# A change to a kernel

A Trainium2 kernel in raw Bass. Each change is traced through the code before it is run; then its result is given, and at the end why.

## The inputs

From the reference program:

~~~python
kernel_name = 'mk_prb_d1_jaxref_r8_ab6775'
_drawn_inputs = setup_inputs
def setup_inputs(seed: int=0):
    np.random.seed(seed)
    _w = jnp.asarray
    def _L0_attn_setup():
        import jax, jax.numpy as jnp
        import numpy as np
        NUM_HEADS = 16
        PAD_ID = 0.0
        key = jax.random.key(seed)
        ks = jax.random.split(key, 9)
        B, T, C = (2, 256, 128)
        x = jax.random.normal(ks[0], (B, T, C), dtype=jnp.float32)
        lim = (6.0 / (C + C)) ** 0.5
        def w(k):
            return jax.random.uniform(k, (C, C), dtype=jnp.float32, minval=-lim, maxval=lim)
        def b(k):
            return jax.random.uniform(k, (C,), dtype=jnp.float32)
        return {'x': x, 'wq_w': w(ks[1]), 'wq_b': b(ks[2]), 'wk_w': w(ks[3]), 'wk_b': b(ks[4]), 'wv_w': w(ks[5]), 'wv_b': b(ks[6]), 'wo_w': w(ks[7]), 'wo_b': b(ks[8])}
    _L0_attn_in = _L0_attn_setup()
    def _L0_ffn_setup():
        import jax, jax.numpy as jnp
        import numpy as np
        N_EXP = 8
        TOP_K = 2
        CAPACITY_FACTOR = 1.25
        key = jax.random.key(seed)
        ks = jax.random.split(key, 5)
        B, T, D = (4, 128, 128)
        H = 4 * D
        E = N_EXP
        x = jax.random.normal(ks[0], (B, T, D), jnp.float32)
        gate_w = jax.random.normal(ks[1], (D, E), jnp.float32) * 0.02
        c_fc = jax.random.normal(ks[2], (E, D, H), jnp.float32) * 0.02
        fc_bias = jnp.zeros((E, 1, H), jnp.float32)
        c_proj = jax.random.normal(ks[3], (E, H, D), jnp.float32) * 0.02
        proj_bias = jnp.zeros((E, 1, D), jnp.float32)
        return dict(x=x, gate_w=gate_w, c_fc=c_fc, fc_bias=fc_bias, c_proj=c_proj, proj_bias=proj_bias)
    _L0_ffn_in = _L0_ffn_setup()
    _d = {'L0_attn_x': _L0_attn_in['x'], 'L0_attn_wq_w': _L0_attn_in['wq_w'], 'L0_attn_wq_b': _L0_attn_in['wq_b'], 'L0_attn_wk_w': _L0_attn_in['wk_w'], 'L0_attn_wk_b': _L0_attn_in['wk_b'], 'L0_attn_wv_w': _L0_attn_in['wv_w'], 'L0_attn_wv_b': _L0_attn_in['wv_b'], 'L0_attn_wo_w': _L0_attn_in['wo_w'], 'L0_attn_wo_b': _L0_attn_in['wo_b'], 'L0_ffn_gate_w': _L0_ffn_in['gate_w'], 'L0_ffn_c_fc': _L0_ffn_in['c_fc'], 'L0_ffn_fc_bias': _L0_ffn_in['fc_bias'], 'L0_ffn_c_proj': _L0_ffn_in['c_proj'], 'L0_ffn_proj_bias': _L0_ffn_in['proj_bias']}
    _x0 = _d['L0_attn_x']
    _d['L0_attn_x'] = jax.random.normal(jax.random.fold_in(jax.random.key(seed), 1), (8, 512, 128), dtype=_x0.dtype)
    del _x0
    return _d
def setup_inputs(seed=0):
    import zlib
    import numpy as np
    out = dict(_drawn_inputs(seed))
    spreads = {'L0_ffn_fc_bias': (0.0, 0.625), 'L0_ffn_proj_bias': (0.0, 0.1)}
    factors = {'L0_attn_wk_b': 8.0}
    for name, (base, spread) in spreads.items():
        noise = np.random.default_rng([zlib.crc32(name.encode()), seed]).standard_normal(out[name].shape)
        drawn = base * np.exp(spread * noise) if base else spread * noise
        out[name] = jnp.asarray(drawn.astype(out[name].dtype))
    for name, factor in factors.items():
        out[name] = (out[name] * factor).astype(out[name].dtype)
    return out
~~~

## The kernel

This version passes the check below. Parts that the changes do not touch are left out, as marked.

~~~python
from contextlib import ExitStack
import concourse.bass as bass
from concourse import mybir
from concourse.alu_op_type import AluOpType as ALU
F32 = mybir.dt.float32
F32R = mybir.dt.float32r
I32 = mybir.dt.int32
ACT = mybir.ActivationFunctionType
AX = mybir.AxisListType
P = 128
B, T, C = 8, 512, 128
H, DH = 16, 8
E, TOPK = 8, 2
HID = 4 * C
N = B * T
CAP = int(1.25 * N * TOPK / E)
SLOTS = E * CAP
NT = N // P
TT = T // P
HC = HID // P
ST = CAP // P
SCALE = float(DH) ** -0.5
EPS = 1e-5
MASKED = -float(2 ** 100)
UH = 8
UNITS = H // UH
GROUPS = 2 * TT
GB = UNITS * GROUPS
LEAD = 7
TURNED_AT, PROJECTED_AT, MAXIMA_AT = 3, 5, 2
FILL_AT = (12, 15)
HALVES = 2 * UNITS
QUAD = 4
STRIP = P // QUAD
ROW_MASK = 3 * DH
ROW_MAX = STRIP - 2
NR_MAX, NR_EXP = ROW_MAX, STRIP
HI, LO = (1, 0), (0, 1)
ONES_AT, MASK_AT = 2 * DH + 1, 2 * DH
STACK = 2 * DH + 2
BIGSLOT = 4.0 * SLOTS
CH = [(0, 512), (512, 512), (1024, 256)]
NCH = len(CH)
KN = TOPK * NT
EXPERTS_AFTER = 3
N_CONST, N_LATER = 8, 3
WR_DMAS, LOAD_DMAS, MAX_DMAS = 2, 8, 4
ZERO_DMAS = 10
D_FIRST = (LEAD + 4) * 2
D_TURN = GB * 2 + 3
D_EXPERTS_FROM = D_FIRST + EXPERTS_AFTER * D_TURN + D_TURN - 1
GROUPS_BEFORE = (EXPERTS_AFTER + 1) * GB + 4
def early(g, first):
    return g in (GROUPS + 2, PROJECTED_AT + 1) or (g in (2, TURNED_AT + 1) and not first)
def heads(g, first):
    return (2, 3, 0, 1) if early(g, first) else (0, 1, 2, 3)
class Count:
    def __init__(self, since=0):
        self.count, self.since = 0, since
    def step(self, k=1):
        self.count += k
        self.since += k
    def value(self, k=0):
        return self.count + k
def x_filled(b, g):
    n = b * GB + g
    experts_before = E * HC * NCH if n >= GROUPS_BEFORE else 0
    attn_turned = (n - TURNED_AT - 1) // GB if n > TURNED_AT else 0
    return 1 + 4 * (n + 1) + (n + 4 - MAXIMA_AT) // 4 + attn_turned + experts_before
def maxima_taken(m):
    return x_filled(0, 4 * (m - 1) + MAXIMA_AT - 1) + 1 if m else 1
BETWEEN = [("rows", 0), ("rows", 1), ("rows", 2), ("results", 0), ("results", 1), ("results", 2)]
D_EXPERT = len(BETWEEN)
def rows_item(e, c):
    return D_EXPERTS_FROM + (NCH + (e - 1) * D_EXPERT + BETWEEN.index(("rows", c)) if e else c - 2)
def results_end(e):
    return D_EXPERTS_FROM + NCH + (e + 1) * D_EXPERT - (NCH if e == E - 1 else 0)
def build(nc, x, wq, wk, wv, gate, wo, bq, bk, bv, bo, c_fc, fcb, c_proj, pjb, ident_d, prefix_d, keys_d, tail_d, out):
    with ExitStack() as ctx:
        def sb(name, shape, dt=F32):
            return ctx.enter_context(nc.sbuf_tensor(name, shape, dt))
        def ps(name, shape=(P, 512)):
            return ctx.enter_context(nc.psum_tensor(name, list(shape), F32))
        def sem(name):
            return ctx.enter_context(nc.semaphore(name))
        stacks = nc.dram_tensor("stacks", [B, H, 2, STACK, T], F32, kind="Internal").ap()
        slot_x = nc.dram_tensor("slot_x", [SLOTS, C], F32, kind="Internal").ap()
        slot_y = nc.dram_tensor("slot_y", [SLOTS, C], F32, kind="Internal").ap()
# ... lines 89 to 91 left out
        ones_r = sb("ones_r", [P, P], F32R)
        ones = sb("ones", [P, P])
# ... lines 94 to 101 left out
        QK = [[sb(f"QK{u}{q}", [P, 2, T], F32R) for q in range(2)] for u in range(UNITS)]
        Q, K = ([[QK[u][q][:, w, :] for q in range(2)] for u in range(UNITS)] for w in range(2))
# ... lines 104 to 125 left out
        scan, rank = (wfc[q][:].rearrange("p (n e) -> p n e", e=E) for q in range(2))
        total = wpj[0][:].rearrange("p h c -> p (h c)").rearrange("p (n e) -> p n e", e=E)
# ... lines 128 to 132 left out
        unused = sb("unused", [P, 1])
# ... lines 134 to 138 left out
        kmax = sb("kmax", [P, NT])
        hot = sb("hot", [P, KN, E], F32R)
        keep = sb("keep", [P, KN])
        gap = sb("gap", [P, NT])
        prob = sb("prob", [P, KN])
# ... lines 144 to 177 left out
        s_gexp = sem("s_gexp")
        s_ranks = sem("s_ranks")
        s_scan = sem("s_scan")
        s_prob = sem("s_prob")
# ... lines 182 to 190 left out
        s_dd = sem("s_dd")
# ... lines 192 to 206 left out
        def rows(t, b, k=0, n=TT):
            return t[:, bass.ds(b * TT + k, n), :]
        def wait(eng, s, value):
            if value > 0:
                eng.wait_ge(s, value)
        def each_batch(step):
            for b in range(B):
                step(b, b % 2)
        def each_turn(turn):
            for b in range(B):
                turn(b, b == EXPERTS_AFTER, b == B - 1)
        def gathered(b, n):
            n += (b % 4) * TOPK * TT
            return xn_all[:, n, :] if b < 4 else hid_f[:, n * C:(n + 1) * C]
        block = ctx.enter_context(nc.Block())
        @block.sync
        def _(sp):
            def load_x(b):
                sp.dma_start(rows(acc, b), rows(x_v, b)).then_inc(s_xin[b], 16)
# ... lines 226 to 238 left out
            def write_stacks(b, q):
                sp.wait_ge(s_lo, b * 2 + 2)
                for w in range(2):
                    sp.dma_start(stacks[b, :, w, 0:2 * DH, :].rearrange("h (c s) t -> h c (s t)", s=2),
                                 parts[w, q].rearrange("p s t -> p (s t)")).then_inc(s_wr[b], 16)
            def load_quad(b, u, q):
                h0 = u * UH + QUAD * q
                if u == 0 and q == 0:
                    sp.wait_ge(s_wr[b], WR_DMAS * 16)
                    sp.wait_ge(s_wm[b % 2], b // 2 * 16 + 16)
                for h in range(QUAD):
                    at = STRIP * h
                    crossed = stacks[b, h0 + h, :, 0:2 * DH, :].rearrange("w r t -> r w t")
                    high = bass.AP(stacks.tensor, stacks[b, h0 + h, 0, HI[0], :].offset,
                                   [[2 * T, DH + 1], [(STACK + HI[1] - HI[0]) * T, 2], [1, T]])
                    sp.dma_start(QK[u][q][at:at + 2 * DH, :, :].bitcast(F32), crossed).then_inc(s_load[u][q], 16)
                    sp.dma_start(QK[u][q][at + 2 * DH:at + ROW_MASK + 1, :, :].bitcast(F32), high).then_inc(s_load[u][q], 16)
            def max_rows(u, q, m):
                sp.wait_ge(s_xd, maxima_taken(m))
                for h in range(QUAD):
                    at = STRIP * h + ROW_MAX
                    sp.dma_start(QK[u][q][at:at + 2, 0, :].bitcast(F32), nmT[q][2 * TT * h:2 * TT * (h + 1), :].bitcast(F32)
                                 ).then_inc(s_nq[q], 16)
# ... lines 262 to 274 left out
            def load_rows(e):
                sp.dma_start(xe[:], slot_x_v[e]).then_inc(s_xe, 16)
            def load_expert(e):
                q = e % 2
                sp.dma_start(wfc[q][:], c_fc[e]).then_inc(s_w[q], 16)
                sp.dma_start(wpj[q][:], c_pj_v[e]).then_inc(s_w[q], 16)
                sp.dma_start(fcb_s[q][:], fcb[e]).then_inc(s_w[q], 16)
                sp.dma_start(pjb_s[q][:], pjb[e].to_broadcast([P, C])).then_inc(s_w[q], 16)
            def experts():
                sp.wait_ge(s_dd, rows_item(0, NCH - 1) + 1)
                load_rows(1)
                for e in range(E):
                    if e + 2 < E:
                        sp.wait_ge(s_dd, rows_item(e + 1, NCH - 1) + 1)
                        load_rows(e + 2)
                    sp.wait_ge(s_dd, results_end(e))
                    sp.dma_start(slot_y_v[e], ye[:]).then_inc(s_slot, 16)
                    if e + 2 < E:
                        load_expert(e + 2)
            c_pj_v = c_proj.rearrange("e (h p) c -> e p h c", p=P)
            def turn(b, with_experts, last):
                m = b * HALVES + 2
                if last:
                    max_rows(1, 0, m)
                    max_rows(1, 1, m + 1)
                    return
                sp.wait_ge(s_x, x_filled(b, 3))
                load_quad(b + 1, 0, 0)
                max_rows(1, 0, m)
                sp.wait_ge(s_x, x_filled(b, 7))
                load_quad(b + 1, 0, 1)
                max_rows(1, 1, m + 1)
                sp.wait_ge(s_x, x_filled(b, 11))
                load_quad(b + 1, 1, 0)
                max_rows(0, 0, m + 2)
                if with_experts:
                    for q in range(2):
                        sp.wait_ge(s_put[q], KN // 2 * 16)
                    load_rows(0)
                    for e in range(2):
                        load_expert(e)
                sp.wait_ge(s_x, x_filled(b, 15))
                load_quad(b + 1, 1, 1)
                max_rows(0, 1, m + 3)
                if with_experts:
                    experts()
            def put_out(b):
                sp.dma_start(rows(out_v, b), rows(acc, b)).then_inc(s_out, 16)
# ... lines 323 to 328 left out
        def _(pool):
# ... lines 330 to 334 left out
            pool.wait_ge(s_later, N_LATER * 16)
            nc.gpsimd.memset(ones_r[:].bitcast(F32), 1.0)
            nc.gpsimd.tensor_copy(prefix_r[:], prefix[:]).then_inc(s_prefix, 1)
            def front(b, q):
                pool.wait_ge(s_xn, b + 1)
                pool.wait_ge(s_xT, b + 1)
                wait(pool, s_wm[q], b // 2 * 16)
                if b > 0:
                    add_bv(b - 1)
                nc.gpsimd.tensor_scalar(mrow[q][:], xT[q][0:1, :], 0.0, MASKED, ALU.is_equal, ALU.mult).then_inc(s_mask, 1)
                pool.wait_ge(s_mask, b + 1)
                pool.dma_start(stacks[bass.ds(b, 1), :, 1, MASK_AT, :], mrow[q][:, None, :].bitcast(F32).to_broadcast([1, H, T])
                               ).then_inc(s_wm[q], 16)
            def add_bv(b):
                pool.wait_ge(s_ve, b * 2 + 2)
                nc.gpsimd.tensor_tensor(rows(v_all, b), rows(v_all, b), bv_s[:, None, :].to_broadcast([P, TT, C]), ALU.add)
            each_batch(front)
            add_bv(B - 1)
# ... lines 353 to 359 left out
            def link(ins):
                ins.then_inc(s_slots, 1)
                steps[0] += 1
                pool.wait_ge(s_slots, steps[0])
            pool.wait_ge(s_ranks, 1)
            pool.wait_ge(s_scan, 1)
            flat = [t.rearrange("p n e -> p (n e)") for t in (scan[:], total[:], rank[:], hot[:].bitcast(F32))]
            link(nc.gpsimd.tensor_tensor(flat[0], flat[0], flat[1], ALU.subtract))
            link(nc.gpsimd.tensor_tensor(flat[2], flat[0], flat[2], ALU.add))
            nc.gpsimd.tensor_tensor(scan[:], hot[:].bitcast(F32), keys[:, None, E:2 * E].to_broadcast([P, KN, E]), ALU.mult)
            link(nc.gpsimd.tensor_tensor(flat[2], flat[2], flat[3], ALU.mult))
            for half in (4, 2, 1):
                nc.gpsimd.tensor_tensor(rank[:, :, 0:half], rank[:, :, 0:half], rank[:, :, half:2 * half], ALU.add)
                link(nc.gpsimd.tensor_tensor(scan[:, :, 0:half], scan[:, :, 0:half], scan[:, :, half:2 * half], ALU.add))
            r_at, r_base = rank[:, :, 0], scan[:, :, 0]
            link(nc.gpsimd.tensor_scalar(keep[:], r_at, float(CAP), None, ALU.is_lt))
            link(nc.gpsimd.tensor_tensor(slot_f[:], r_at, keep[:], ALU.mult))
            link(nc.gpsimd.tensor_tensor(slot_f[:], slot_f[:], r_base, ALU.add))
            nc.gpsimd.tensor_copy(get_i[:], slot_f[:])
            link(nc.gpsimd.tensor_scalar(put_f[:], keep[:], -BIGSLOT, BIGSLOT, ALU.mult, ALU.add))
            link(nc.gpsimd.tensor_tensor(put_f[:], put_f[:], slot_f[:], ALU.add))
            pool.wait_ge(s_prob, 1)
            nc.gpsimd.tensor_tensor(wgt[:], prob[:], keep[:], ALU.mult)
            link(nc.gpsimd.tensor_copy(put_i[:], put_f[:]))
            for b in range(B):
# ... lines 385 to 394 left out
            for k in range(TOPK):
                for n in range(NT):
                    col = k * NT + n
                    wait(pool, s_put[col % 2], col // 2 * 16)
                    pool.indirect_dma_start(slot_x, bass.IndirectOffsetOnAxis(ap=put_i[:, col:col + 1], axis=0),
                                            xn_all[:, n, :], None, bounds_check=SLOTS - 1, oob_is_err=False
                                            ).then_inc(s_put[col % 2], 16)
            for e in range(E):
# ... lines 403 to 405 left out
                nc.gpsimd.tensor_tensor(wfc_parts[q][0][:].rearrange(wide, c=P), wfc[q][:].rearrange(wide, c=P),
                                        ones[:, None, :].to_broadcast([P, HC, P]), ALU.mult).then_inc(s_split, 1)
                pool.wait_ge(s_split, e * 2 + 1)
                nc.gpsimd.tensor_tensor(wfc_parts[q][1][:], wfc[q][:], wfc_parts[q][0][:].bitcast(F32), ALU.subtract
                                        ).then_inc(s_split, 1)
            pool.wait_ge(s_slot, E * 16 + 16)
            for b in range(B):
                for k in range(TOPK):
                    for n in range(TT):
                        col = k * NT + b * TT + n
                        if k * TT + n >= 2:
                            pool.wait_ge(s_get[b][n % 2], (k * TT + n) // 2 * 16)
                        elif b > 0:
                            pool.wait_ge(s_get[b - 1][n % 2], TOPK * TT // 2 * 16)
                        pool.indirect_dma_start(gathered(b, k * TT + n), None, slot_y,
                                                bass.IndirectOffsetOnAxis(ap=get_i[:, col:col + 1], axis=0),
                                                bounds_check=SLOTS - 1, oob_is_err=False).then_inc(s_get[b][n % 2], 16)
        @block.scalar
        def _(act):
            def high(b, q):
                if b > 1:
                    act.wait_ge(s_wr[b - 2], WR_DMAS * 16)
                for w, bias in ((0, bq_s), (1, bk_s)):
                    act.wait_ge(s_qk, b * 2 + w + 1)
                    nc.scalar.activation(parts[w, q][:, HI[w], :].bitcast(F32R), bQK[w][:], ACT.Identity, bias=bias[:]
                                         ).then_inc(s_hi, 1)
            def values(b):
                for h in range(2):
                    act.wait_ge(s_vg, b * 2 + h + 1)
                    pv = bD[h][:, 0, 0:2 * (C + E)].rearrange("p (n c) -> p n c", n=2)
                    nc.scalar.copy(rows(v_all, b, 2 * h, 2), pv[:, :, 0:C])
                    nc.scalar.copy(rows(logit, b, 2 * h, 2), pv[:, :, C:C + E]).then_inc(s_ve, 1)
            def front(b, q):
                act.wait_ge(s_var, b + 1)
                if b == 0:
                    act.wait_ge(s_eps, 1)
                nc.scalar.activation(std[q][:], mv[q][:, :, 1], ACT.Sqrt, bias=eps[:]).then_inc(s_std, 1)
                if b > 0:
                    high(b - 1, 1 - q)
                    values(b - 1)
                act.wait_ge(s_tp, b + 1)
                wait(act, s_vg, (b - 1) * 2)
                wait(act, s_mask, b - 1)
                nc.scalar.copy(xT[q], bX[q][:]).then_inc(s_xT, 1)
# ... lines 450 to 452 left out
            act.wait_ge(s_gap, 1)
            nc.scalar.activation(gap[:], gap[:], ACT.Exp).then_inc(s_gexp, 1)
            act.wait_ge(s_rank, 1)
            nc.scalar.copy(rank[:].rearrange("p n e -> p (n e)"), bX[1][:])
            nc.scalar.copy(total[:].rearrange("p n e -> p (n e)"), bPV[:]).then_inc(s_ranks, 1)
            x = Count()
            def next_x():
                act.wait_ge(s_x, x.value(1))
                return bX[x.value() % 3]
            def taken(ins):
                ins.then_inc(s_xd, 1)
                x.step()
            def maxima(m, q):
                wait(act, s_nq[q], m // 2 * (MAX_DMAS * 16))
                taken(nc.scalar.copy(nmT[q][:], next_x()[0:QUAD * 2 * TT, 0:P]))
            def group(b, g, last=False, first=False):
                n = b * GB + g
                if g % 4 == MAXIMA_AT and not (last and g // 4 == 3):
                    maxima(b * HALVES + g // 4 + 1, (g // 4 + 1) % 2)
                if g == 1 and not first:
                    sums(b * UNITS - 1)
                if g == GROUPS + 1:
                    sums(b * UNITS)
                if g in FILL_AT and b < B - 1:
                    fill_v(b + 1, (FILL_AT.index(g),))
                wait(act, s_pv, n - 1)
                for h in heads(g, b == 0):
                    taken(nc.scalar.activation(probs[:, (g % 2) * 4 + h, :], next_x()[:], ACT.Exp, scale=SCALE))
                if g == TURNED_AT and not first:
                    take_attnT()
            def take_attnT():
                taken(nc.scalar.copy(attnT[:], next_x()[:]))
            def fill_v(b, halves):
                wait(act, s_pv, (b - 1) * GB)
                if b == 0:
                    act.wait_ge(s_fill, 6)
                va = v_aug[b % 2][:].rearrange("p j (u r) c -> p (j u) r c", u=UNITS)
                vs = rows(v_all, b).rearrange("p j (u r c) -> p (j u) r c", u=UNITS, c=DH)
                for q in halves:
                    nc.scalar.copy(va[:, :, 4 * q:4 * q + 4, DH * q:DH * (q + 1)], vs[:, :, 4 * q:4 * q + 4, :]
                                   ).then_inc(s_vaug, 1)
            def sums(unit):
                act.wait_ge(s_pv, (unit + 1) * GROUPS)
                nc.scalar.copy(pv_s[:], bPV[:]).then_inc(s_pvo, 1)
            def table(function):
                nc.scalar.activation(unused[:], eps[:], function)
            def experts():
                table(ACT.Gelu)
                for e in range(E):
                    q = e % 2
                    for hc in range(HC):
                        for c, (c0, w) in enumerate(CH):
                            taken(nc.scalar.activation(hid[:, hc, c0:c0 + w], next_x()[:, 0:w], ACT.Gelu,
                                                       bias=fcb_s[q][:, hc:hc + 1]))
                table(ACT.Exp)
            fill_v(0, (0, 1))
            maxima(0, 0)
            for g in range(4):
                group(0, g, first=True)
            def turn(b, with_experts, last):
                for g in range(4, GB):
                    group(b, g, last)
                if last:
                    sums(b * UNITS + 1)
                    take_attnT()
                    return
                for g in range(4):
                    group(b + 1, g)
                if with_experts:
                    experts()
            each_turn(turn)
        @block.vector
        def _(dve):
            chain = [0]
            def link(ins):
                ins.then_inc(s_chain, 1)
                chain[0] += 1
                dve.wait_ge(s_chain, chain[0])
            F = 2
            def moments(b, q):
                dve.wait_ge(s_xin[b], 16)
                for k in range(TT):
                    last = nc.vector.bn_stats(stats[q][:, k, :], rows(acc, b, k, 1).rearrange("p n c -> p (n c)"))
                last.then_inc(s_chain, 1)
                dve.wait_ge(s_chain, b * F + 1 if b == 0 else b * F)
                for k in range(TT):
                    last = nc.vector.bn_aggr(mv[q][:, k, :], stats[q][:, k, :])
                last.then_inc(s_var, 1)
            def norm(b, q):
                dve.wait_ge(s_std, b + 1)
                nc.vector.reciprocal(rstd[q][:], std[q][:]).then_inc(s_chain, 1)
                dve.wait_ge(s_chain, (b + 1) * F if b == B - 1 else (b + 1) * F + 1)
                for k in range(TT):
                    last = nc.vector.tensor_scalar(rows(xn_all, b, k, 1).rearrange("p n c -> p (n c)"),
                                                   rows(acc, b, k, 1).rearrange("p n c -> p (n c)"),
                                                   mv[q][:, k, 0:1], rstd[q][:, k:k + 1], ALU.subtract, ALU.mult)
                last.then_inc(s_xn, 1)
            def late(b, q):
                for w, bias in ((0, bq_s), (1, bk_s)):
                    dve.wait_ge(s_hi, b * 2 + w + 1)
                    nc.vector.scalar_tensor_tensor(out=parts[w, q][:, LO[w], :].bitcast(F32R), in0=bQK[w][:], scalar=bias[:],
                                                   in1=parts[w, q][:, HI[w], :], op0=ALU.add, op1=ALU.subtract).then_inc(s_lo, 1)
            def front(b, q):
                if b < B - 1:
                    moments(b + 1, 1 - q)
                norm(b, q)
                if b > 0:
                    late(b - 1, 1 - q)
            nc.vector.memset(eps[:], EPS).then_inc(s_eps, 1)
            nc.vector.memset(ones[:], 1.0).then_inc(s_slot, 16)
            moments(0, 0)
            each_batch(front)
            late(B - 1, 1)
            chain[0] = B * F
            dve.wait_ge(s_later, N_LATER * 16)
            lg = logit[:]
            hot_k = hot[:].rearrange("p (k n) e -> p k n e", k=TOPK)
            wide = [P, NT, E]
            dve.wait_ge(s_ve, 2 * B)
            for k in range(TOPK):
                link(nc.vector.tensor_reduce(top[:, k, :], lg, AX.X, ALU.max))
                link(nc.vector.tensor_tensor(r_eq[:], lg, top[:, k, :, None].to_broadcast(wide), ALU.is_equal))
                link(nc.vector.tensor_tensor(r_key[:], r_eq[:], keys[:, None, 0:E].to_broadcast(wide), ALU.mult))
                link(nc.vector.tensor_reduce(kmax[:], r_key[:], AX.X, ALU.max))
                ins = nc.vector.tensor_tensor(hot_k[:, k], r_key[:], kmax[:, :, None].to_broadcast(wide), ALU.is_equal)
                if k == TOPK - 1:
                    ins.then_inc(s_hot, 1)
                else:
                    link(ins)
                    link(nc.vector.scalar_tensor_tensor(out=lg, in0=hot_k[:, k].bitcast(F32), scalar=MASKED, in1=lg, op0=ALU.mult,
                                                        op1=ALU.add))
            nc.vector.tensor_tensor(gap[:], top[:, 1, :], top[:, 0, :], ALU.subtract).then_inc(s_gap, 1)
            d = Count()
            own = Count()
            own.step(chain[0])
            def chained(ins):
                ins.then_inc(s_chain, 1)
                own.step()
                dve.wait_ge(s_chain, own.value())
            def bank():
                return bD[d.value() % 2]
            def take():
                dve.wait_ge(s_d, d.value(1))
            def scores_max(s):
                q, k = (s // TT) % 2, s % TT
                for pair in range(2):
                    take()
                    nc.vector.tensor_reduce(nmax[q][:, k, 2 * pair:2 * pair + 2], bank()[:], AX.X, ALU.max, negate=True
                                            ).then_inc(s_dd, 1)
                    d.step()
                if k == TT - 1:
                    dve.wait_ge(s_dd, d.value())
                    by_head = nmax[q][:].rearrange("p k h -> p h k")
                    by_one = ones[:, None, 0:TT].to_broadcast([P, QUAD, TT])
                    chained(nc.vector.tensor_tensor(nmhl[q][:, :, 0, :], by_head, by_one, ALU.mult))
                    nc.vector.tensor_tensor(nmhl[q][:, :, 1, :], by_head, nmhl[q][:, :, 0, :].bitcast(F32), ALU.subtract
                                            ).then_inc(s_nm, 1)
            def normalise(u):
                take()
                src = bank()[:, 0, :].rearrange("p (k c) -> p k c", c=P)
                sums = bank()[:, 0, :].rearrange("p (kg c) -> p kg c", c=32)[:, :, 2 * DH:2 * DH + 2]
                chained(nc.vector.reciprocal(rsum[:].rearrange("p k g q -> p (k g) q"), sums))
                for q in range(2):
                    o = attn[:, :, u * 64 + q * 32:u * 64 + (q + 1) * 32].rearrange("p k (g c) -> p k g c", c=DH)
                    i0 = src.rearrange("p k (g c) -> p k g c", c=32)[:, :, :, DH * q:DH * (q + 1)]
                    last = nc.vector.tensor_tensor(o, i0, rsum[:, :, :, q:q + 1].to_broadcast([P, TT, 4, DH]), ALU.mult)
                last.then_inc(s_dd, 1)
                d.step()
            def take_out(b):
                take()
                last = nc.vector.tensor_tensor(rows(acc, b), bank()[:, 0, :].rearrange("p (k c) -> p k c", c=C), rows(acc, b),
                                               ALU.add)
                d.step()
                return last
            def rows_in(e, c):
                c0, w = CH[c]
                hi, lo = (t[:, c0:c0 + w] for t in xeT[e % 2])
                take()
                chained(nc.vector.tensor_copy(hi, bank()[:, 0, 0:w]))
                nc.vector.tensor_tensor(lo, bank()[:, 0, 0:w], hi.bitcast(F32), ALU.subtract).then_inc(s_dd, 1)
                d.step()
            def add_bias(b):
                chained(nc.vector.tensor_tensor(rows(acc, b), rows(acc, b), bo_s[:, None, :].to_broadcast([P, TT, C]), ALU.add))
            def experts():
                def results(e, c):
                    if c == 0:
                        dve.wait_ge(s_slot, e * 16 + 16)
                    take()
                    c0, w = CH[c]
                    k0, nk = c0 // P, w // P
                    nc.vector.tensor_tensor(ye[:, k0:k0 + nk, :], bank()[:, 0, 0:w].rearrange("p (k c) -> p k c", c=C),
                                            pjb_s[e % 2][:, None, :].to_broadcast([P, nk, C]), ALU.add).then_inc(s_dd, 1)
                    d.step()
                dve.wait_ge(s_dd, d.value())
                add_bias(0)
                for e in range(E - 1):
                    for kind, c in BETWEEN:
                        if kind == "rows":
                            rows_in(e + 1, c)
                        else:
                            results(e, c)
                    add_bias(e + 1)
                for c in range(NCH):
                    results(E - 1, c)
            def combine(b):
                for q in range(2):
                    dve.wait_ge(s_get[b][q], TOPK * TT // 2 * 16)
                dve.wait_ge(s_dd, d.value())
                for k in range(TOPK):
                    for n in range(TT):
                        t, col = b * TT + n, k * NT + b * TT + n
                        last = nc.vector.scalar_tensor_tensor(out=acc[:, t, :], in0=gathered(b, k * TT + n),
                                                              scalar=wgt[:, col:col + 1], in1=acc[:, t, :], op0=ALU.mult,
                                                              op1=ALU.add)
                    if k == 0:
                        chained(last)
                return last
            def group(b, g, last=False, first=False):
                if not last or g + LEAD < GB:
                    scores_max((g + LEAD) % UH)
                if g == 1 and not first:
                    normalise(1)
                if g == PROJECTED_AT and b > 0:
                    take_out(b - 1).then_inc(s_dd, 1)
                if g == GROUPS + 1:
                    normalise(0)
            scores_max(0)
            dve.wait_ge(s_gexp, 1)
            chained(nc.vector.tensor_scalar(kmax[:], gap[:], 1.0, None, ALU.add))
            chained(nc.vector.reciprocal(prob[:, 0:NT], kmax[:]))
            nc.vector.tensor_tensor(prob[:, NT:KN], prob[:, 0:NT], gap[:], ALU.mult).then_inc(s_prob, 1)
            dve.wait_ge(s_ranks, 1)
            for e in range(E):
                last = nc.vector.tensor_tensor_scan(scan[:, :, e], ones[:, 0:KN], total[:, :, e], 0.0, ALU.mult, ALU.add)
            last.then_inc(s_scan, 1)
            for s in range(1, LEAD):
                scores_max(s)
            for g in range(4):
                group(0, g, first=True)
            def turn(b, with_experts, last):
                for g in range(4, GB):
                    group(b, g, last)
                if last:
                    for summed in range(B - 1):
                        combine(summed).then_inc(s_comb, 1)
                    dve.wait_ge(s_dd, d.value())
                    normalise(1)
                    chained(combine(B - 1))
                    take_out(b).then_inc(s_comb, 1)
                    return
                for g in range(4):
                    if g == 3 and with_experts:
                        for c in range(NCH):
                            rows_in(0, c)
                    group(b + 1, g)
                if with_experts:
                    experts()
            each_turn(turn)
        @block.tensor
        def _(pe):
            def products(b, q):
                pe.wait_ge(s_xT, b + 1)
                pe.wait_ge(s_const, N_CONST * 16)
                for w, weights in ((0, wq_s), (1, wk_s)):
                    wait(pe, s_lo, b * 2 - 1 + w)
                    nc.tensor.matmul(bQK[w][:], weights[:], xT[q], start=True, stop=True).then_inc(s_qk, 1)
                for h in range(2):
                    wait(pe, s_ve, b * 2 - 1 + h)
                    for n in range(2):
                        k = 2 * h + n
                        last = nc.tensor.matmul(bD[h][:, 0, n * (C + E):(n + 1) * (C + E)], xT[q][:, k * P:(k + 1) * P], wvg_s[:],
                                                start=True, stop=True)
                    last.then_inc(s_vg, 1)
            def front(b, q):
                if b > 0:
                    products(b - 1, 1 - q)
                pe.wait_ge(s_xn, b + 1)
                wait(pe, s_xT, b - 1)
                for k in range(TT):
                    last = nc.tensor.transpose(bX[q][:, k * P:(k + 1) * P], rows(xn_all, b, k, 1).rearrange("p n c -> p (n c)"),
                                               ident[:])
                last.then_inc(s_tp, 1)
            pe.wait_ge(s_ident, 16)
            each_batch(front)
            products(B - 1, 1)
            d = Count()
            hot_f = hot[:].rearrange("p n e -> p (n e)")
            def free():
                wait(pe, s_dd, d.value(-1))
                return bD[d.value() % 2]
            def done(ins):
                ins.then_inc(s_d, 1)
                d.step()
            x = Count()
            def next_x():
                wait(pe, s_xd, x.value(-2))
                return bX[x.value() % 3]
            def filled(ins):
                ins.then_inc(s_x, 1)
                x.step()
            def scores_for_max(b, u, s, pair):
                q, k = s // TT, s % TT
                if k == 0 and pair == 0:
                    pe.wait_ge(s_load[u][q], b * (LOAD_DMAS * 16) + LOAD_DMAS * 16)
                to = free()
                for n in range(2):
                    h = 2 * pair + n
                    rows_used = slice(STRIP * h, STRIP * h + NR_MAX)
                    last = nc.tensor.matmul(to[:, n, :], Q[u][q][rows_used, k * P:(k + 1) * P], K[u][q][rows_used, :],
                                            start=True, stop=True)
                done(last)
            def unused_products():
                to = free()
                for n in range(2):
                    at = STRIP * n
                    nc.tensor.matmul(to[:, n, :], Q[1][1][at:at + NR_MAX, 0:P], K[1][1][at:at + NR_MAX, :], start=True, stop=True)
            def maxima(m, q):
                pe.wait_ge(s_nm, m + 1)
                filled(nc.tensor.transpose(next_x()[0:QUAD * 2 * TT, 0:P],
                                           nmhl[q][:].rearrange("p h s k -> p (h s k)").bitcast(F32), ident[:]))
            def scores(b, g, h):
                u, q, j = g // GROUPS, (g % GROUPS) // 4, g % 4
                if j == 0 and h == heads(g, b == 0)[0]:
                    pe.wait_ge(s_nq[q], (b * UNITS + u) * (MAX_DMAS * 16) + MAX_DMAS * 16)
                rows_used = slice(STRIP * h, STRIP * h + NR_EXP)
                filled(nc.tensor.matmul(next_x()[:], K[u][q][rows_used, j * P:(j + 1) * P], Q[u][q][rows_used, :],
                                        start=True, stop=True))
                if h == heads(g, b == 0)[-1]:
                    exp_done[b * GB + g] = x.value()
            exp_done = {}
            def with_v(b, g, half):
                u, q, j = g // GROUPS, (g % GROUPS) // 4, g % 4
                whole = g % GROUPS == 0
                if whole and half == 0:
                    return
                pe.wait_ge(s_xd, exp_done[b * GB + g])
                if g == 0:
                    pe.wait_ge(s_vaug, 2 * b + 2)
                if whole:
                    wait(pe, s_pvo, b * UNITS + u)
                at = slice(0, T) if whole else slice(half * T // 2, (half + 1) * T // 2)
                for h in range(QUAD):
                    last = nc.tensor.matmul(bPV[32 * h:32 * h + 32, at], v_aug[b % 2][:, j, u * UH + QUAD * q + h, :],
                                            probs[:, (g % 2) * 4 + h, at], start=whole,
                                            stop=(g % GROUPS == GROUPS - 1 and half == 1))
                if half == 1:
                    last.then_inc(s_pv, 1)
            def turned(src, to, n=TT):
                for k in range(n):
                    last = nc.tensor.transpose(to[:, k * P:(k + 1) * P], src(k), ident[:])
                return last
            def output_sums(b, u):
                pe.wait_ge(s_pvo, b * UNITS + u + 1)
                done(turned(lambda k: pv_s[:, k * P:(k + 1) * P], free()[:, 0, :]))
                sums_at[0] = d.value()
            def project():
                pe.wait_ge(s_xd, attn_at[0])
                to = free()
                for k in range(TT):
                    last = nc.tensor.matmul(to[:, 0, k * P:(k + 1) * P], attnT[:, k * P:(k + 1) * P], wo_s[:], start=True,
                                            stop=True)
                done(last)
            def attn_turned():
                pe.wait_ge(s_dd, sums_at[0])
                filled(turned(lambda k: attn[:, k, :], next_x()))
                attn_at[0] = x.value()
            sums_at, attn_at = [0], [0]
            def group(b, g, last=False, first=False):
                def ahead(pair):
                    head = g + LEAD
                    if head < GB:
                        scores_for_max(b, head // UH, head % UH, pair)
                    elif not last:
                        scores_for_max(b + 1, 0, head - GB, pair)
                    else:
                        unused_products()
                def values(half):
                    if first and g == 1 and half == 0:
                        keep_clock(2)
                    if g > 0:
                        with_v(b, g - 1, half)
                    elif not first:
                        with_v(b - 1, GB - 1, half)
                    elif half == 0:
                        keep_clock(3)
                def full_products():
                    unused = next_x()
                    for _ in range(3):
                        nc.tensor.matmul(unused[:], ones_r[:], hot_f, start=True, stop=True)
                order = heads(g, b == 0)
                if early(g, b == 0):
                    ahead(0)
                    scores(b, g, order[0])
                    scores(b, g, order[1])
                    values(0)
                else:
                    scores(b, g, order[0])
                    scores(b, g, order[1])
                    values(0)
                    ahead(0)
                scores(b, g, order[2])
                scores(b, g, order[3])
                values(1)
                ahead(1)
                if g % 4 == MAXIMA_AT - 1 and not (last and g // 4 == 3):
                    maxima(b * HALVES + g // 4 + 1, (g // 4 + 1) % 2)
                if g == 1 and first:
                    full_products()
                if g == 1 and not first:
                    output_sums(b - 1, 1)
                if g == TURNED_AT and not first:
                    attn_turned()
                if g == PROJECTED_AT and b > 0:
                    project()
                if g == GROUPS + 1:
                    output_sums(b, 0)
                    full_products()
            def rows_in(e, c):
                pe.wait_ge(s_xe, e * 16 + 16)
                c0, w = CH[c]
                done(turned(lambda k: xe[:, c0 // P + k, :], free()[:, 0, :], w // P))
                return d.value()
            def experts(chunks):
                def up(e, chunks):
                    q = e % 2
                    pe.wait_ge(s_split, e * 2 + 2)
                    coming = []
                    for hc in range(HC):
                        for c, (c0, w) in enumerate(CH):
                            if hc == 0:
                                pe.wait_ge(s_dd, chunks[c])
                            hi, lo = (t[:, hc * P:(hc + 1) * P] for t in wfc_parts[q])
                            rows_hi, rows_lo = (t[:, c0:c0 + w] for t in xeT[q])
                            to = next_x()[:, 0:w]
                            nc.tensor.matmul(to, lo, rows_hi, start=True, stop=False)
                            nc.tensor.matmul(to, hi, rows_hi, start=False, stop=False)
                            filled(nc.tensor.matmul(to, hi, rows_lo, start=False, stop=True))
                            gelu_done[c] = x.value()
                        if hc > 0 and e + 1 < E:
                            coming.append(rows_in(e + 1, hc - 1))
                    return coming
                gelu_done = [0] * NCH
                def down(e, c):
                    c0, w = CH[c]
                    pe.wait_ge(s_xd, gelu_done[c])
                    to = free()
                    for k in range(w // P):
                        for hc in range(HC):
                            last = nc.tensor.matmul(to[:, 0, k * P:(k + 1) * P], hid[:, hc, c0 + k * P:c0 + (k + 1) * P],
                                                    wpj[e % 2][:, hc, :], start=(hc == 0), stop=(hc == HC - 1))
                    done(last)
                for e in range(E):
                    chunks = up(e, chunks)
                    for c in range(NCH):
                        down(e, c)
            pe.wait_ge(s_ve, 2 * B)
            pe.wait_ge(s_lo, 2 * B)
            for n in range(5):
                if n == 4:
                    for pair in range(2):
                        scores_for_max(0, 0, 0, pair)
                nc.tensor.matmul(bPV[:], ident[:], rows(xn_all, B - 1).rearrange("p n c -> p (n c)"), start=True, stop=True)
            pe.wait_ge(s_prefix, 1)
            pe.wait_ge(s_xT, B)
            pe.wait_ge(s_hot, 1)
            nc.tensor.matmul(bX[1][:], prefix_r[:], hot_f, start=True, stop=True)
            nc.tensor.matmul(bPV[:], ones_r[:], hot_f, start=True, stop=True).then_inc(s_rank, 1)
            def keep_clock(n):
                for _ in range(n):
                    nc.tensor.matmul(bPV[:], ones_r[:], hot_f, start=True, stop=True)
            for s in range(1, LEAD):
                if s == 2:
                    pe.wait_ge(s_ranks, 1)
                for pair in range(2):
                    if s >= 2:
                        keep_clock({(2, 0): 6, (2, 1): 5}.get((s, pair), 3))
                    if (s, pair) == (5, 0):
                        maxima(0, 0)
                    scores_for_max(0, 0, s, pair)
            keep_clock(4)
            for g in range(4):
                group(0, g, first=True)
            def turn(b, with_experts, last):
                for g in range(4, GB):
                    group(b, g, last)
                if last:
                    for half in range(2):
                        with_v(b, GB - 1, half)
                    output_sums(b, 1)
                    attn_turned()
                    project()
                    return
                for g in range(4):
                    if g == 3 and with_experts:
                        chunks = [rows_in(0, c) for c in range(NCH)]
                    group(b + 1, g)
                if with_experts:
                    experts(chunks)
            each_turn(turn)
def kernel(L0_attn_x, L0_attn_wq_w, L0_attn_wq_b, L0_attn_wk_w, L0_attn_wk_b, L0_attn_wv_w, L0_attn_wv_b, L0_attn_wo_w,
           L0_attn_wo_b, L0_ffn_gate_w, L0_ffn_c_fc, L0_ffn_fc_bias, L0_ffn_c_proj, L0_ffn_proj_bias):
    import numpy as np
    import concourse.bacc as bacc
    from concourse.bass_utils import run_bass_kernel_spmd
    def turned(w):
        return np.ascontiguousarray(np.asarray(w).T)
    tail = np.zeros((5, 2, T), np.float32)
    tail[0:2, 0] = 1.0
    tail[2:4, 1] = 1.0
    tail[4] = 1.0
    keys = np.concatenate([E - np.arange(E), CAP * np.arange(E)]).astype(np.float32)
    ins = {
        "x": np.asarray(L0_attn_x).reshape(N, C),
        "wq": turned(L0_attn_wq_w), "wk": turned(L0_attn_wk_w), "wv": turned(L0_attn_wv_w),
        "gate": np.asarray(L0_ffn_gate_w), "wo": turned(L0_attn_wo_w),
        "bq": np.asarray(L0_attn_wq_b).reshape(C, 1), "bk": np.asarray(L0_attn_wk_b).reshape(C, 1),
        "bv": np.asarray(L0_attn_wv_b).reshape(1, C), "bo": np.asarray(L0_attn_wo_b).reshape(1, C),
        "c_fc": np.asarray(L0_ffn_c_fc),
        "fcb": np.ascontiguousarray(np.asarray(L0_ffn_fc_bias).reshape(E, HC, P).transpose(0, 2, 1)),
        "c_proj": np.asarray(L0_ffn_c_proj), "pjb": np.asarray(L0_ffn_proj_bias),
        "ident": np.eye(P, dtype=np.float32),
        "prefix": np.triu(np.ones((P, P), np.float32), 1),
        "keys": np.tile(keys, (P, 1)),
        "tail": tail,
# ... lines 977 to 979 left out
    for name, a in ins.items():
        a = np.ascontiguousarray(a)
        arrays[f"in_{name}"] = a
        args.append(nc.dram_tensor(f"in_{name}", a.shape, mybir.dt.from_np(a.dtype), kind="ExternalInput").ap())
    out = nc.dram_tensor("out_0", [N, C], F32, kind="ExternalOutput").ap()
# ... lines 985 to 988 left out
~~~

## The check

Each version is built for the chip and then run in the instruction-level simulator with its race detector on. The run must end, and the outputs must be finite and agree with the reference within bounds. A version can fail by a data race, a semaphore race, a deadlock, NaN or inf, wrong values, a read of memory that it has not written, or a refusal by the build. The simulator fills memory that was never written with NaN and refuses most reads of bytes that still belong to an earlier tile.

## Change 1, to the kernel above

~~~diff
--- before.py
+++ after.py
@@ -677,16 +677,19 @@
                 if g == GROUPS + 1:
                     normalise(0)
             scores_max(0)
-            dve.wait_ge(s_gexp, 1)
-            chained(nc.vector.tensor_scalar(kmax[:], gap[:], 1.0, None, ALU.add))
-            chained(nc.vector.reciprocal(prob[:, 0:NT], kmax[:]))
-            nc.vector.tensor_tensor(prob[:, NT:KN], prob[:, 0:NT], gap[:], ALU.mult).then_inc(s_prob, 1)
-            dve.wait_ge(s_ranks, 1)
-            for e in range(E):
-                last = nc.vector.tensor_tensor_scan(scan[:, :, e], ones[:, 0:KN], total[:, :, e], 0.0, ALU.mult, ALU.add)
-            last.then_inc(s_scan, 1)
+            def places():
+                dve.wait_ge(s_gexp, 1)
+                chained(nc.vector.tensor_scalar(kmax[:], gap[:], 1.0, None, ALU.add))
+                chained(nc.vector.reciprocal(prob[:, 0:NT], kmax[:]))
+                nc.vector.tensor_tensor(prob[:, NT:KN], prob[:, 0:NT], gap[:], ALU.mult).then_inc(s_prob, 1)
+                dve.wait_ge(s_ranks, 1)
+                for e in range(E):
+                    last = nc.vector.tensor_tensor_scan(scan[:, :, e], ones[:, 0:KN], total[:, :, e], 0.0, ALU.mult, ALU.add)
+                last.then_inc(s_scan, 1)
             for s in range(1, LEAD):
                 scores_max(s)
+                if s == TT - 1:
+                    places()
             for g in range(4):
                 group(0, g, first=True)
             def turn(b, with_experts, last):
@@ -761,10 +764,10 @@
                     last = nc.tensor.matmul(to[:, n, :], Q[u][q][rows_used, k * P:(k + 1) * P], K[u][q][rows_used, :],
                                             start=True, stop=True)
                 done(last)
-            def unused_products():
+            def unused_products(pair):
                 to = free()
                 for n in range(2):
-                    at = STRIP * n
+                    at = STRIP * (2 * pair + n)
                     nc.tensor.matmul(to[:, n, :], Q[1][1][at:at + NR_MAX, 0:P], K[1][1][at:at + NR_MAX, :], start=True, stop=True)
             def maxima(m, q):
                 pe.wait_ge(s_nm, m + 1)
@@ -816,6 +819,10 @@
                 pe.wait_ge(s_dd, sums_at[0])
                 filled(turned(lambda k: attn[:, k, :], next_x()))
                 attn_at[0] = x.value()
+            def full_products(n):
+                unused = next_x()
+                for _ in range(n):
+                    nc.tensor.matmul(unused[:], ones_r[:], hot_f, start=True, stop=True)
             sums_at, attn_at = [0], [0]
             def group(b, g, last=False, first=False):
                 def ahead(pair):
@@ -825,7 +832,7 @@
                     elif not last:
                         scores_for_max(b + 1, 0, head - GB, pair)
                     else:
-                        unused_products()
+                        unused_products(pair)
                 def values(half):
                     if first and g == 1 and half == 0:
                         keep_clock(2)
@@ -835,10 +842,6 @@
                         with_v(b - 1, GB - 1, half)
                     elif half == 0:
                         keep_clock(3)
-                def full_products():
-                    unused = next_x()
-                    for _ in range(3):
-                        nc.tensor.matmul(unused[:], ones_r[:], hot_f, start=True, stop=True)
                 order = heads(g, b == 0)
                 if early(g, b == 0):
                     ahead(0)
@@ -857,7 +860,7 @@
                 if g % 4 == MAXIMA_AT - 1 and not (last and g // 4 == 3):
                     maxima(b * HALVES + g // 4 + 1, (g // 4 + 1) % 2)
                 if g == 1 and first:
-                    full_products()
+                    full_products(3)
                 if g == 1 and not first:
                     output_sums(b - 1, 1)
                 if g == TURNED_AT and not first:
@@ -866,7 +869,7 @@
                     project()
                 if g == GROUPS + 1:
                     output_sums(b, 0)
-                    full_products()
+                    full_products(3)
             def rows_in(e, c):
                 pe.wait_ge(s_xe, e * 16 + 16)
                 c0, w = CH[c]
@@ -924,10 +927,10 @@
                 if s == 2:
                     pe.wait_ge(s_ranks, 1)
                 for pair in range(2):
-                    if s >= 2:
-                        keep_clock({(2, 0): 6, (2, 1): 5}.get((s, pair), 3))
                     if (s, pair) == (5, 0):
                         maxima(0, 0)
+                    if s >= 2:
+                        keep_clock({(5, 0): 6, (5, 1): 5}.get((s, pair), 3))
                     scores_for_max(0, 0, s, pair)
             keep_clock(4)
             for g in range(4):
@@ -938,8 +941,11 @@
                 if last:
                     for half in range(2):
                         with_v(b, GB - 1, half)
+                    full_products(3)
                     output_sums(b, 1)
+                    full_products(4)
                     attn_turned()
+                    full_products(3)
                     project()
                     return
                 for g in range(4):
~~~

### Trace

1. The hunks in order.
   - DVE: the block from `dve.wait_ge(s_gexp, 1)` to `last.then_inc(s_scan, 1)` becomes `places()`, called after `scores_max(3)` instead of after `scores_max(0)`.
   - PE: `unused_products(pair)` reads QK[1][1] at rows `STRIP * (2 * pair + n)` and writes a bD bank pair.
   - PE: `full_products(n)` leaves `group` for the enclosing function. It reads ones_r and hot_f and writes a bX bank.
   - Both existing callers pass 3, and the `ahead` branch passes `pair`.
   - PE preamble: `maxima(0, 0)` goes ahead of the bPV fillers at s = 5, and the filler counts change.
   - PE tail: three `full_products` calls are added, with 3, 4 and 3 matmuls.

2. Can moving `places` close a cycle? Its waits need s_gexp and s_ranks. ACT raises s_gexp after `act.wait_ge(s_gap, 1)`, and s_gap is raised by DVE before `scores_max(0)`. ACT raises s_ranks after `act.wait_ge(s_rank, 1)`, which PE raises with the ones_r product before its s = 1 scores. Neither needs anything from `places`. PE waits for s_ranks at s == 2, and that too comes only from ACT. DVE in scores_max(1..3) needs s_d values up to 8, which PE issues for s = 0..3. `free()` needs s_dd ≥ d−1: for s = 3, pair 1, d = 7, so 6 is needed, and DVE supplies that from its earlier reductions. No edge runs back.

3. Who waits on what `places` raises? Pool does, with `pool.wait_ge(s_scan, 1)` and `pool.wait_ge(s_prob, 1)`. Those are simply later. What Pool raises afterwards (s_put, s_split, s_get) is needed by SP in turn 3 at g = 11, by the experts, and by `combine`. All of these are far after `scores_max(3)` in DVE program order, so the delay cannot trap DVE.

4. Does the order on s_chain hold? `chained` increments and waits on `own.value()`, counted in emitted program order. `scores_max(3)` now calls `chained` once before the two in `places`. The Python counter follows the call order, so each wait equals the number of increments emitted so far, all on DVE. The kmax → reciprocal → prob dependency retains its two chained waits. The product `prob[:, 0:NT]` × gap comes after the chained reciprocal. Names in `places` resolve: `last` and `e` are local, and `scan`, `total` and `chained` come from enclosing scopes.

5. Did DVE work at s = 1..3 rely on the removed earlier s_ranks wait? It reads bD and writes nmax[0], then nmhl[0] and s_nm. bD[0] and bD[1] were last read by ACT in `values`, and PE waits `pe.wait_ge(s_ve, 2 * B)` before the first scores. The allocations of nmax and nmhl are among the left-out lines; the printed lines show no alias with scan, rank or total, which live in wfc and wpj[0]. ACT's copies write rank and total, and neither is touched by `scores_max`. Overwriting of scan and total by `load_expert` sits behind both s_put waits, which Pool reaches only after s_scan. That order is intact.

6. PE preamble: `maxima(0, 0)` waits `s_nm >= 1`, raised in `scores_max(3)`, which now precedes `places` on DVE. PE has by then issued s = 0..4, so the 8 banks needed exist. `next_x()` at x = 0 waits for nothing and gives bX[0]. Its last reader was ACT's xT copy, covered by `pe.wait_ge(s_xT, B)`. The fillers write bPV with start=True. The ACT read of bPV into total is ordered by `pe.wait_ge(s_ranks, 1)` at s == 2, and the first filler is still at s = 2. `{(5, 0): 6, (5, 1): 5}` with default 3 is only a count.

7. unused_products: for pair 1 the starts are 64 and 96, with rows 64–93 and 96–125. Are these written? `load_quad` fills offsets 0–15 and 16–24 for each h of 0..3. Offsets 25–29 come from left-out lines. `scores_for_max` with h = 2, 3 reads exactly these row ranges and starts, so the operands match a real consumer. Does the b = 7 load precede? The first unused product is at g = 9 (9 + 7 = 16 = GB). The s_load[1][1] wait for b = 7 is at head 12, g = 5. The SP `max_rows(1, 1, ...)` DMA writes offsets 30–31 of each strip, namely 30–31, 62–63, 94–95 and 126–127. These are disjoint from the reads.

8. Row tiles. The PSUM page of the Trainium skill says different row tiles must not write one bank × quadrant at the same time. Pair 0 now puts row tile 0 in `to[:, 0]`, and pair 1 puts row tile 2 there. d does not step between them, so the bank is the same. Can they overlap? Between ahead(0) and ahead(1) comes `values(1)`, whose `with_v(..., 1)` always issues four matmuls with 128 contraction rows, occupying every row group. TensorE matmuls start and complete in program order per the TensorE page, so a full-row matmul separates them. Between ahead(1) at g and ahead(0) at g + 1: g = 9 → 10 (early) has `output_sums` and `full_products(3)`, both full-row. For g = 11..15, `values(0)` works on g−1 = 10..14, none of them `whole`, so it issues full-row matmuls. At g = 9 itself, `with_v(b, 8, 0)` returns, but the bank was acquired by `free()`, and the preceding ahead(1) of g = 8 wrote the other bD pair and stepped d. The separation holds at each place.

9. Bank against DVE: `free()` waits s_dd ≥ d−1, so item d−2, the last real user of bD[d % 2], has been drained. A later `output_sums` reuses that bank on PE itself, and DVE reads only after s_d.

10. Tail `full_products`. Let X be x after the last scores of b = 7. `with_v(7, 15, ·)` waits s_xd ≥ exp_done = X, so everything is drained.
   - The first call needs X−2 and takes bX[X % 3].
   - ACT concurrently copies bPV into pv_s, a different bank.
   - The second call uses the same bX bank, with no reader pending.
   - `attn_turned` then transposes into that bank with fresh writes, and ACT's `take_attnT` waits for s_x = X + 1, raised by the last transpose. In-order completion puts the fillers before that.
   - The third call has x = X + 1, needs X−1 and takes bX[(X+1) % 3], not the bank that ACT is reading.

   `project` then waits attn_at = X + 1, which ACT supplies. The fillers raise no semaphore and change no count.

11. Are the filler inputs alive at the end? hot is written only by the DVE top-k and read elsewhere in the printed lines. ones_r is set once by Pool, ahead of s_prefix. `full_products` already reads both at b = 7, g = 9. Their 512-column fp32 outputs fill exactly one bank. `full_products` is defined after `next_x`, `hot_f` and `x` and before any call.

12. Weighing: no step produced a fault. The riskiest new access is the pair-1 unused product, a new row tile into an unstepped bank. It is closed by `with_v`'s full-row matmuls between the pairs, and by the s_load[1][1] wait at head 12 for its data. The moved `places` is next, closed by s_scan and s_prob still gating Pool. The forecast is a pass, with small doubt left for the left-out allocations.

Verdict before the run: it passes the check (chance of passing: 92 in 100).

### Result

The version failed with a data race.

~~~text
PsumBankConflict: PSUM bank conflict (core 0): PE WRITE(bD1) and the earlier PE WRITE(bD1) both use PSUM bank 5, partitions 0-31, and nothing orders them: the earlier instruction is PE instruction #2885 and engine PE is only synchronized with PE instructions through #2883. PSUM collision: two Tensor Engine matmuls from different row tiles (stationary operands at SBUF partitions 0 and 64, tiling mode 32x128) write the same PSUM bank quadrant (partitions 0-127 and 0-127) without ordering. The PE array runs different row tiles of one tiling mode concurrently; on trn2 this is NRT error 1004 (PSUM_COLLISION) at 4 or more fp32 columns per matmul and silently wrong sums at 1-2 columns.
Prior Instruction I-8547 :  PE Matmult wait:S[s_dd]>=324 out=[dt.float32@bD1_set:[[1024, 128], [1, 512]]] in=[dt.float32r@QK11_set+512:[[1024, 30], [1, 512]], dt.float32r@QK11_set:[[1024, 30], [1, 128]]] start_tensor_calc=True stop_tensor_calc=True tile_size=(32, 128) tile_position=(0, 0) 
Current Instruction I-8560 :  PE Matmult wait:S[s_dd]>=324 out=[dt.float32@bD1_set:[[1024, 128], [1, 512]]] in=[dt.float32r@QK11_set+66048:[[1024, 30], [1, 512]], dt.float32r@QK11_set+65536:[[1024, 30], [1, 128]]] start_tensor_calc=True stop_tensor_calc=True tile_size=(32, 128) tile_position=(64, 0) 
~~~

## Trying a fix

Two PE matmuls write bD1's first bank: I-8547, row tile 0, then I-8560, row tile 64, both waiting s_dd >= 324. So d is 325: the pairs of `unused_products` at b = 7, g = 9. `free()` gives both the same bank because d does not step, and the changed `at = STRIP * (2 * pair + n)` gives pair 1 other rows. Step 8 relied on `with_v` between them; the check does not accept that as ordering. PE's synchronization reaches #2883, one short of covering #2884 and two short of the earlier write, #2885. Each bank needs one row tile of this tiling mode, or a wait or an explicit drain between tiles. Restoring the old rows would also do, but would drop the spread over four strips. Giving each pair its own bD keeps it, provided every item has been drained first.

~~~diff
--- before.py
+++ after.py
@@ -766,5 +766,6 @@
                 done(last)
             def unused_products(pair):
-                to = free()
+                wait(pe, s_dd, d.value())
+                to = bD[pair]
                 for n in range(2):
                     at = STRIP * (2 * pair + n)
~~~

Each unused bank now gets one row tile. Waiting for s_dd at d drains the last scores before g = 9 and `normalise(0)` before g = 10, so no DVE read is overwritten and earlier row tiles are ordered. The new wait could deadlock, but DVE needs only s_d 325 and 326, which PE raises earlier in its own order. Counts stay unchanged. A fault in the tail, not reached before, remains the main doubt. Chance of passing: 91 in 100.

The patched version passed the check.

The run confirms that a separate bD for each pair, after `wait(pe, s_dd, d.value())`, clears the conflict with no deadlock; the patched version was not run on a chip. The patch cures the fault and keeps all four strips. The products now wait until DVE has finished item d − 1, such as `normalise(0)` before g = 10. No run tested the wait and the bank choice apart.

## Why change 1 failed

The PSUM page of the Trainium skill gives the rule: different row tiles must not write one bank × quadrant at once, and software must order them. Before the change, `at = STRIP * n` kept both pairs on one row tile per bank. That page measures an error status for such collisions. Whether a chip would collide with four 128-row matmuls in between was not run.

The trace in hindsight. Step 8 went wrong. It saw that both pairs take one bank with row tiles 0 and 2, then closed on "a full-row matmul separates them". Step 12 repeats that closure. That assumed in-order start and completion on PE, plus a matmul in between, counts as ordering for different row tiles. The TensorE page also shows row tiles running concurrently, about 4 ns apart.

The printed code could show the gap: `unused_products` attaches no `then_inc`, and at g = 9, where the check stopped, no wait between the pairs covers its writes. The furthest is `next_x()` in the group's fourth score, which asks only that ACT has read the group's first score, issued before the first unused product. `with_v` waits on `s_xd` for the scores of g = 8, earlier still.

`scores_for_max` uses the same four strips safely: it calls `done` each time, so pairs alternate banks and `free()` waits for DVE. The patched version alternates banks too, through `bD[pair]`, and waits for DVE itself.

Step 6's "8 banks needed" should read 8 s_d items, and its conclusion stands.

To carry over. When a change gives matmuls operands with a new SBUF start partition, list the row tiles of one tiling mode that write each PSUM bank × quadrant. Where two differ, look for a semaphore wait or an explicit drain that covers the first write, rather than relying on queue order or on other matmuls in between.
